# Adjacency product of scaled features, residual addition and layer normalisation

A Trainium2 kernel in raw Bass, and a series of changes to it. Each change is traced through the code, then its result is given.

The kernel forms sixteen groups of 512 output rows, and each group streams sixteen adjacency tiles from HBM through a ring of four `raw` slots. The scalar engine copies a tile into `a_hi`, which is F32R, the vector engine writes the remainder into `a_lo`, and the tensor engine accumulates three products per chunk of `h_hi`, `h_lo`, `a_hi` and `a_lo` into one of two PSUM banks of `sums`. During the next group the finished bank is copied to `yT`, transposed into `turned`, added to `x_sb` and normalised, and its rows are then stored. In the first group the features are also loaded, scaled by the weights and split into `h_hi` and `h_lo`. Counting semaphores order the engines against one another: `tile_loaded`, `hi_made`, `lo_made` and `tile_used` guard the ring, and `sums_copied`, `sums_turned`, `vec_step`, `var_made`, `root_made`, `rows_made` and `rows_stored` guard the tail of a group.

## The reference

~~~python
import numpy as np
import jax
import jax.numpy as jnp
def _softmax(x, axis=-1):
    return jax.nn.softmax(x, axis=axis)
def _gelu(x):
    return jax.nn.gelu(x, approximate=True)
def _silu(x):
    return jax.nn.silu(x)
def _sigmoid(x):
    return jax.nn.sigmoid(x)
def _layernorm(x, axis=-1, eps=1e-05):
    m = jnp.mean(x, axis=axis, keepdims=True)
    v = jnp.var(x, axis=axis, keepdims=True)
    return (x - m) / jnp.sqrt(v + eps)
def _scatter_add(tgt, idx, src, axis=0):
    return tgt.at[idx].add(src)
def _segment_sum(src, seg, n):
    return jax.ops.segment_sum(src, seg, n)
kernel_name = 'mk_adj_resnorm_d1_adj_r2_49085e'
def setup_inputs(seed: int=0):
    np.random.seed(seed)
    _w = jnp.asarray
    def _rec_inputs():
        import jax
        import jax.numpy as jnp
        _gk = jax.random.key(seed)
        x = -0.0006008 + 1.001 * jax.random.normal(jax.random.fold_in(_gk, 1), (8192, 128), jnp.float32)
        _a = jax.random.bernoulli(jax.random.fold_in(_gk, 2), 0.000976562, (8192, 8192))
        _a = jnp.logical_or(_a, jnp.eye(8192, dtype=bool))
        _af = _a.astype(jnp.float32)
        _af = _af * jax.random.uniform(jax.random.fold_in(_gk, 3), (8192, 8192), jnp.float32, 0.05, 1)
        adj = _af
        return (x, adj)
    x, adj = _rec_inputs()
    def _L0_gnn_setup():
        import jax, jax.numpy as jnp
        import numpy as np
        N = 5000
        F = 128
        key = jax.random.key(seed)
        k1, k2 = jax.random.split(key)
        x = jax.random.normal(k1, (N, F), dtype=jnp.float32)
        A = jax.random.uniform(k2, (N, N), dtype=jnp.float32)
        W = jnp.ones((F,), dtype=jnp.float32)
        return {'input': x, 'A': A, 'W': W}
    _L0_gnn_all = _L0_gnn_setup()
    _L0_gnn_in = {k: v for k, v in _L0_gnn_all.items() if k in ('W',)}
    del _L0_gnn_all
    return {'x': x, 'adj': adj, 'L0_gnn_W': _L0_gnn_in['W']}
def reference(x, adj, L0_gnn_W):
    import jax
    import jax.numpy as jnp
    def _L0_gnn_ref(input, A, W):
        import jax, jax.numpy as jnp
        import numpy as np
        N = 5000
        F = 128
        hidden = input * W
        return A @ hidden
    x = _layernorm(x + _L0_gnn_ref(x, adj, L0_gnn_W), axis=-1)
    return x
_drawn_inputs = setup_inputs
def setup_inputs(seed=0):
    import zlib
    import numpy as np
    out = dict(_drawn_inputs(seed))
    spreads = {'L0_gnn_W': (1.0, 0.2)}
    factors = {}
    for name, (base, spread) in spreads.items():
        noise = np.random.default_rng([zlib.crc32(name.encode()), seed]).standard_normal(out[name].shape)
        drawn = base * np.exp(spread * noise) if base else spread * noise
        out[name] = jnp.asarray(drawn.astype(out[name].dtype))
    for name, factor in factors.items():
        out[name] = (out[name] * factor).astype(out[name].dtype)
    return out
~~~

## The kernel

This version passes the check below.

~~~python
from contextlib import ExitStack
import concourse.bass as bass
from concourse import mybir
F32 = mybir.dt.float32
F32R = mybir.dt.float32r
ALU = mybir.AluOpType
ACT = mybir.ActivationFunctionType
P = 128
ROWS = 512
CHUNKS = 4
RING = 4
EPS = 1e-5
COPY_AFTER = 3
TURN_AFTER = 1
STATS_AFTER = 6
SQRT_AFTER = 8
NORM_AFTER = 10
STORE_AFTER = 15
def resnorm_program(nc, x, adj, w, ident, out):
    _, NC, F = x.shape
    TILES = adj.shape[0]
    TPG = NC // CHUNKS
    GROUPS = TILES // TPG
    BLOCKS = ROWS // P
    LAPS = TPG // RING
    assert F == P and TPG % RING == 0 and GROUPS * ROWS == NC * P
    with ExitStack() as ctx:
        def sb(name, shape, dt=F32):
            return ctx.enter_context(nc.sbuf_tensor(name, shape, dt))
        def sem(name):
            return ctx.enter_context(nc.semaphore(name))
        x_sb = sb("x_sb", [P, NC, F])
        h_hi = sb("h_hi", [P, NC, F], F32R)
        h_lo = sb("h_lo", [P, NC, F], F32R)
        h_full = sb("h_full", [P, 2, CHUNKS, F])
        w_sb = sb("w_sb", [P, F])
        ident_sb = sb("ident_sb", [P, P])
        raw = sb("raw", [P, RING, CHUNKS, ROWS])
        a_hi = sb("a_hi", [P, RING, CHUNKS, ROWS], F32R)
        a_lo = sb("a_lo", [P, RING, CHUNKS, ROWS], F32R)
        yT = sb("yT", [P, ROWS])
        z = sb("z", [P, BLOCKS, F])
        stats = sb("stats", [P, BLOCKS, 6])
        mean = sb("mean", [P, BLOCKS])
        gap = sb("gap", [P, BLOCKS])
        within = sb("within", [P, BLOCKS])
        var = sb("var", [P, BLOCKS])
        root = sb("root", [P, BLOCKS])
        rstd0 = sb("rstd0", [P, BLOCKS])
        newton = sb("newton", [P, BLOCKS])
        rstd = sb("rstd", [P, BLOCKS])
        o_sb = sb("o_sb", [P, BLOCKS, F])
        sums = ctx.enter_context(nc.psum_tensor("sums", [P, 2, ROWS], F32))
        turned = ctx.enter_context(nc.psum_tensor("turned", [P, BLOCKS, F], F32))
        consts_loaded = sem("consts_loaded")
        x_loaded = [sem(f"x_loaded{i}") for i in range(2)]
        tile_loaded = [sem(f"tile_loaded{s}") for s in range(RING)]
        h_made = sem("h_made")
        h_hi_made = sem("h_hi_made")
        h_lo_made = sem("h_lo_made")
        hi_made = sem("hi_made")
        lo_made = sem("lo_made")
        tile_used = sem("tile_used")
        sums_copied = sem("sums_copied")
        sums_turned = sem("sums_turned")
        z_made = sem("z_made")
        vec_step = sem("vec_step")
        var_made = sem("var_made")
        root_made = sem("root_made")
        rows_made = sem("rows_made")
        rows_stored = sem("rows_stored")
        STATS_STEPS = 1 + BLOCKS + 6
        VEC_STEPS = STATS_STEPS + 5
        block = ctx.enter_context(nc.Block())
        @block.sync
        def _(sp):
            def load(g, k):
                slot = k % RING
                sp.dma_start(raw[:, slot], adj[g * TPG + k]).then_inc(tile_loaded[slot], 16)
            def store(g):
                sp.wait_ge(rows_made, (g + 1) * BLOCKS)
                sp.dma_start(out[g], o_sb[:, :, :]).then_inc(rows_stored, 16)
            sp.dma_start(w_sb[:, :], w[:, :].to_broadcast([P, F])).then_inc(consts_loaded, 16)
            sp.dma_start(ident_sb[:, :], ident).then_inc(consts_loaded, 16)
            for k in range(TPG):
                cs = slice(k * CHUNKS, (k + 1) * CHUNKS)
                if k >= 2:
                    sp.wait_ge(h_made, k - 1)
                sp.dma_start(x_sb[:, cs], x[:, cs]).then_inc(x_loaded[k % 2], 16)
                if k >= RING:
                    sp.wait_ge(lo_made, k - RING + 1)
                load(0, k)
            with sp.Fori(1, GROUPS) as g:
                for k in range(TPG):
                    sp.wait_ge(lo_made, g * TPG + (k - RING + 1))
                    load(g, k)
                store(g - 1)
            store(GROUPS - 1)
            sp.wait_ge(rows_stored, 16 * GROUPS)
        @block.scalar
        def _(act):
            def split_tile(g, k):
                slot = k % RING
                act.wait_ge(tile_loaded[slot], (g * LAPS + (k // RING + 1)) * 16)
                if not (isinstance(g, int) and g == 0 and k < RING):
                    act.wait_ge(tile_used, g * TPG + (k - RING + 1))
                act.activation(a_hi[:, slot], raw[:, slot], ACT.Copy).then_inc(hi_made, 1)
            def copy_sums(g, bank):
                act.wait_ge(tile_used, (g + 1) * TPG)
                act.activation(yT[:, :], sums[:, bank], ACT.Copy).then_inc(sums_copied, 1)
            def take_root(g):
                act.wait_ge(var_made, g + 1)
                act.activation(root[:, :], var[:, :], ACT.Sqrt).then_inc(root_made, 1)
            for k in range(TPG):
                cs = slice(k * CHUNKS, (k + 1) * CHUNKS)
                act.wait_ge(h_made, k + 1)
                act.activation(h_hi[:, cs], h_full[:, k % 2], ACT.Copy).then_inc(h_hi_made, 1)
                split_tile(0, k)
            with act.Fori(1, GROUPS) as g:
                for k in range(TPG):
                    split_tile(g, k)
                    if k == COPY_AFTER:
                        copy_sums(g - 1, (g - 1) % 2)
                    if k == SQRT_AFTER:
                        take_root(g - 1)
            copy_sums(GROUPS - 1, (GROUPS - 1) % 2)
            take_root(GROUPS - 1)
        @block.gpsimd
        def _(pool):
            for k in range(TPG):
                cs = slice(k * CHUNKS, (k + 1) * CHUNKS)
                pool.wait_ge(h_hi_made, k + 1)
                pool.tensor_tensor(h_lo[:, cs], h_full[:, k % 2], h_hi[:, cs].bitcast(F32),
                                   ALU.subtract).then_inc(h_lo_made, 1)
        @block.vector
        def _(vec):
            def split_tile(g, k):
                slot = k % RING
                vec.wait_ge(hi_made, g * TPG + (k + 1))
                vec.tensor_tensor(a_lo[:, slot], raw[:, slot], a_hi[:, slot].bitcast(F32),
                                  ALU.subtract).then_inc(lo_made, 1)
            def residual_and_stats(g):
                done = g * VEC_STEPS
                vec.wait_ge(sums_turned, g + 1)
                vec.tensor_tensor(z[:, :, :], turned[:, :, :], x_sb[:, bass.ds(g * BLOCKS, BLOCKS)],
                                  ALU.add).then_inc(vec_step, 1)
                vec.wait_ge(vec_step, done + 1)
                for b in range(BLOCKS):
                    vec.bn_stats(stats[:, b], z[:, b]).then_inc(vec_step, 1)
                vec.wait_ge(vec_step, done + (1 + BLOCKS))
                vec.tensor_tensor(mean[:, :], stats[:, :, 1], stats[:, :, 4], ALU.add).then_inc(vec_step, 1)
                vec.tensor_tensor(gap[:, :], stats[:, :, 1], stats[:, :, 4], ALU.subtract).then_inc(vec_step, 1)
                vec.tensor_tensor(within[:, :], stats[:, :, 2], stats[:, :, 5], ALU.add).then_inc(vec_step, 1)
                vec.wait_ge(vec_step, done + (4 + BLOCKS))
                vec.tensor_scalar(mean[:, :], mean[:, :], 0.5, None, ALU.mult).then_inc(vec_step, 1)
                vec.tensor_tensor(gap[:, :], gap[:, :], gap[:, :], ALU.mult).then_inc(vec_step, 1)
                vec.tensor_scalar(within[:, :], within[:, :], 1.0 / F, EPS, ALU.mult, ALU.add)\
                   .then_inc(vec_step, 1)
                vec.wait_ge(vec_step, done + (7 + BLOCKS))
                vec.scalar_tensor_tensor(out=var[:, :], in0=gap[:, :], scalar=0.25, in1=within[:, :],
                                         op0=ALU.mult, op1=ALU.add).then_inc(var_made, 1)
            def normalise(g):
                done = g * VEC_STEPS + STATS_STEPS
                vec.wait_ge(root_made, g + 1)
                vec.reciprocal(rstd0[:, :], root[:, :]).then_inc(vec_step, 1)
                vec.wait_ge(vec_step, done + 1)
                vec.tensor_tensor(newton[:, :], rstd0[:, :], rstd0[:, :], ALU.mult).then_inc(vec_step, 1)
                vec.wait_ge(vec_step, done + 2)
                vec.tensor_tensor(newton[:, :], newton[:, :], var[:, :], ALU.mult).then_inc(vec_step, 1)
                vec.wait_ge(vec_step, done + 3)
                vec.tensor_scalar(newton[:, :], newton[:, :], -0.5, 1.5, ALU.mult, ALU.add)\
                   .then_inc(vec_step, 1)
                vec.wait_ge(vec_step, done + 4)
                vec.tensor_tensor(rstd[:, :], rstd0[:, :], newton[:, :], ALU.mult).then_inc(vec_step, 1)
                vec.wait_ge(vec_step, done + 5)
                if not (isinstance(g, int) and g == 0):
                    vec.wait_ge(rows_stored, g * 16)
                for b in range(BLOCKS):
                    vec.tensor_scalar(o_sb[:, b], z[:, b], mean[:, b:b + 1], rstd[:, b:b + 1],
                                      ALU.subtract, ALU.mult).then_inc(rows_made, 1)
            def hidden(k):
                cs = slice(k * CHUNKS, (k + 1) * CHUNKS)
                vec.wait_ge(x_loaded[k % 2], 16 * (k // 2 + 1))
                if k >= 2:
                    vec.wait_ge(h_lo_made, k - 1)
                vec.tensor_tensor(h_full[:, k % 2], x_sb[:, cs],
                                  w_sb[:, :].unsqueeze(1).to_broadcast([P, CHUNKS, F]),
                                  ALU.mult).then_inc(h_made, 1)
            vec.wait_ge(consts_loaded, 32)
            hidden(0)
            for k in range(TPG):
                if k + 1 < TPG:
                    hidden(k + 1)
                split_tile(0, k)
            with vec.Fori(1, GROUPS) as g:
                for k in range(TPG):
                    split_tile(g, k)
                    if k == STATS_AFTER:
                        residual_and_stats(g - 1)
                    if k == NORM_AFTER:
                        normalise(g - 1)
            residual_and_stats(GROUPS - 1)
            normalise(GROUPS - 1)
        @block.tensor
        def _(pe):
            def products(g, k, bank):
                slot = k % RING
                pe.wait_ge(hi_made, g * TPG + (k + 1))
                for c in range(CHUNKS):
                    pe.matmul(sums[:, bank], h_hi[:, k * CHUNKS + c], a_hi[:, slot, c],
                              start=(k == 0 and c == 0), stop=False)
                    pe.matmul(sums[:, bank], h_lo[:, k * CHUNKS + c], a_hi[:, slot, c],
                              start=False, stop=False)
                pe.wait_ge(lo_made, g * TPG + (k + 1))
                for c in range(CHUNKS):
                    mm = pe.matmul(sums[:, bank], h_hi[:, k * CHUNKS + c], a_lo[:, slot, c],
                                   start=False, stop=(k == TPG - 1 and c == CHUNKS - 1))
                mm.then_inc(tile_used, 1)
            def turn(g):
                pe.wait_ge(sums_copied, g + 1)
                for b in range(BLOCKS):
                    t = pe.transpose(turned[:, b], yT[:, b * P:(b + 1) * P], ident_sb[:, :])
                t.then_inc(sums_turned, 1)
            for k in range(TPG):
                pe.wait_ge(h_lo_made, k + 1)
                products(0, k, 0)
            pe.wait_ge(consts_loaded, 32)
            with pe.Fori(1, GROUPS) as g:
                for k in range(TPG):
                    products(g, k, g % 2)
                    if k == TURN_AFTER:
                        turn(g - 1)
            turn(GROUPS - 1)
def kernel(x, adj, L0_gnn_W):
    import numpy as np
    import concourse.bacc as bacc
    from concourse.bass_utils import run_bass_kernel_spmd
    n, f = x.shape
    groups, chunks = n // ROWS, n // P
    arrays = {
        "x_l": np.ascontiguousarray(np.asarray(x).reshape(chunks, P, f).transpose(1, 0, 2)),
        "adj_l": np.ascontiguousarray(
            np.asarray(adj).reshape(groups, ROWS, chunks // CHUNKS, CHUNKS, P).transpose(0, 2, 4, 3, 1)
        ).reshape(groups * chunks // CHUNKS, P, CHUNKS, ROWS),
        "w_l": np.asarray(L0_gnn_W).reshape(1, f),
        "ident_l": np.eye(P, dtype=np.float32),
    }
    nc = bacc.Bacc("TRN2", target_bir_lowering=False, num_devices=1)
    aps = [nc.dram_tensor(name, a.shape, F32, kind="ExternalInput").ap() for name, a in arrays.items()]
    out = nc.dram_tensor("out_l", [groups, P, ROWS // P, f], F32, kind="ExternalOutput").ap()
    resnorm_program(nc, *aps, out)
    r = run_bass_kernel_spmd(nc, [arrays], core_ids=[0])
    return r.results[0]["out_l"].transpose(0, 2, 1, 3).reshape(n, f)
~~~

## The check

Each version is built for the chip and then run in the instruction-level simulator with its race detector on. The run must end, and the outputs must be finite and agree with the reference within bounds. A version can fail by a data race (a PSUM bank conflict among them), a semaphore race, a deadlock, NaN or inf, wrong values, a read of memory that it has not written, or a refusal by the build. The simulator fills memory that was never written with NaN and refuses most reads of bytes that still belong to an earlier tile.

## Change 1, to the kernel above

~~~diff
--- before.py
+++ after.py
@@ -30,8 +30,8 @@
         def sem(name):
             return ctx.enter_context(nc.semaphore(name))
         x_sb = sb("x_sb", [P, NC, F])
-        h_hi = sb("h_hi", [P, NC, F], F32R)
-        h_lo = sb("h_lo", [P, NC, F], F32R)
+        h_hi = sb("h_hi", [P, NC, F])
+        h_lo = sb("h_lo", [P, NC, F])
         h_full = sb("h_full", [P, 2, CHUNKS, F])
         w_sb = sb("w_sb", [P, F])
         ident_sb = sb("ident_sb", [P, P])
@@ -88,11 +88,11 @@
                     sp.wait_ge(h_made, k - 1)
                 sp.dma_start(x_sb[:, cs], x[:, cs]).then_inc(x_loaded[k % 2], 16)
                 if k >= RING:
-                    sp.wait_ge(lo_made, k - RING + 1)
+                    sp.wait_ge(tile_used, k - RING + 1)
                 load(0, k)
             with sp.Fori(1, GROUPS) as g:
                 for k in range(TPG):
-                    sp.wait_ge(lo_made, g * TPG + (k - RING + 1))
+                    sp.wait_ge(tile_used, g * TPG + (k - RING + 1))
                     load(g, k)
                 store(g - 1)
             store(GROUPS - 1)
@@ -207,14 +207,10 @@
                 slot = k % RING
                 pe.wait_ge(hi_made, g * TPG + (k + 1))
                 for c in range(CHUNKS):
-                    pe.matmul(sums[:, bank], h_hi[:, k * CHUNKS + c], a_hi[:, slot, c],
-                              start=(k == 0 and c == 0), stop=False)
-                    pe.matmul(sums[:, bank], h_lo[:, k * CHUNKS + c], a_hi[:, slot, c],
-                              start=False, stop=False)
+                    pe.wait_ge(lo_made, g * TPG + (k + 1)) if c==0 else None
+                    mm = pe.matmul(sums[:, bank], h_hi[:, k * CHUNKS + c], raw[:, slot, c],
+                              start=(k == 0 and c == 0), stop=(k == TPG - 1 and c == CHUNKS - 1))
                 pe.wait_ge(lo_made, g * TPG + (k + 1))
-                for c in range(CHUNKS):
-                    mm = pe.matmul(sums[:, bank], h_hi[:, k * CHUNKS + c], a_lo[:, slot, c],
-                                   start=False, stop=(k == TPG - 1 and c == CHUNKS - 1))
                 mm.then_inc(tile_used, 1)
             def turn(g):
                 pe.wait_ge(sums_copied, g + 1)
~~~

The change declares `h_hi` and `h_lo` as F32, replaces the three matmuls per chunk by one of `h_hi` with `raw`, issued after a wait on `lo_made`, and makes the loads wait on `tile_used`. Two things are to be checked: whether `tile_used` implies that every reader of a `raw` slot has finished before its reload, and whether the single product gives `sums` the needed accuracy.

Three engines read a slot of `raw`: the scalar engine copying to `a_hi`, the vector engine in `split_tile`, and the tensor engine in the new matmul. For tile t, counted over all groups, the tensor engine waits for `hi_made` >= t+1 and, at `c==0`, for `lo_made` >= t+1, so both other readers are done before its first matmul. `mm` is the matmul with c = 3 and carries the increment of `tile_used`. The Trainium skill (TensorE: Matmul & The Clock Gate) states that matmuls end in program order, so t+1 increments cover all four. The load of tile t+4 waits for exactly `tile_used` >= t+1, and so does the rewrite of `a_hi`. Neither wait looks forward.

`h_hi` is now F32 and `ACT.Copy` fills it from the F32 buffer `h_full`, so it holds all of h and `h_lo` is zero. `raw` is F32 too, so the types match and one product carries both whole factors. The 64 matmuls of a group, 16 tiles of 4 chunks, add into one bank, with `start` only at `k == 0 and c == 0`.

Verdict: it passes the check.

Result: the version passed the check.

## Change 2, on top of change 1

~~~diff
--- before.py
+++ after.py
@@ -207,7 +207,6 @@
                 slot = k % RING
                 pe.wait_ge(hi_made, g * TPG + (k + 1))
                 for c in range(CHUNKS):
-                    pe.wait_ge(lo_made, g * TPG + (k + 1)) if c==0 else None
                     mm = pe.matmul(sums[:, bank], h_hi[:, k * CHUNKS + c], raw[:, slot, c],
                               start=(k == 0 and c == 0), stop=(k == TPG - 1 and c == CHUNKS - 1))
                 pe.wait_ge(lo_made, g * TPG + (k + 1))
~~~

The change removes the wait on `lo_made` that stood in front of the first matmul of `products`, and keeps the one that stands after the loop. Two things are to be checked: whether the wait on `hi_made` suffices for the matmul to read `raw`, and whether `tile_used` still implies that the vector engine has finished with the `raw` and `a_hi` slots before they are rewritten.

For tile t, counted over all groups, the scalar engine waits on `tile_loaded[slot]`, copies `raw` to `a_hi` and raises `hi_made` to t+1. A matmul behind `hi_made` >= t+1 therefore finds the tile landed, and the vector engine's read does not conflict with it. The first place holds.

`mm.then_inc(tile_used, 1)` belongs to the matmul with c = 3, issued before the remaining `lo_made` wait. So `tile_used` = t+1 implies only `lo_made` >= t, from the preceding call. First-group loads also wait on `h_made` >= k-1, hence on `hidden(k - 2)`, queued behind `split_tile(0, k - 4)`; the Trainium skill (PSUM — Partial Sum Buffer) calls the VectorE queue a strict FIFO. The last such wait, 14 at k = 15, reaches `hidden(13)`, which precedes `split_tile(0, 12)`.

`load(1, 0)` adds only `tile_used` >= 13. Tile 12's matmuls can give that while `split_tile(0, 12)` still reads slot 0, so the DMA overwrites `raw` under the read. Rewrites of `a_hi` wait for the reload, so the load meets the gap first.

Verdict: it fails with a data race.

Result: the version failed with a data race.

~~~text
RaceCondition: Single-core race (core 0)
WRITE(raw) without proper synchronization with prior op READ(raw) which is DVE instruction #27, but this WRITE is only synchronized with DVE instructions through #26. The current op is SDMA packets on HWDGE queue of SP (qSPDynamicHW) engines 0,1,2,3,4,5,6,7,8,9,10,11,12,13,14,15 (#34 on engine 0).
Prior Instruction I-569 : DVE TensorTensor wait:S[hi_made]>=13 out=[dt.float32r@a_lo_set:[[8192, 128], [1, 2048]]] in=[dt.float32@raw_set:[[8192, 128], [1, 2048]], dt.float32@a_hi_set:[[8192, 128], [1, 2048]]] op=AluOpType.subtract  update:S[lo_made]++1
[cut]
~~~

## Change 3, on top of change 1

~~~diff
--- before.py
+++ after.py
@@ -88,6 +88,7 @@
                     sp.wait_ge(h_made, k - 1)
                 sp.dma_start(x_sb[:, cs], x[:, cs]).then_inc(x_loaded[k % 2], 16)
                 if k >= RING:
+                    sp.wait_ge(lo_made, k - RING + 1)
                     sp.wait_ge(tile_used, k - RING + 1)
                 load(0, k)
             with sp.Fori(1, GROUPS) as g:
@@ -207,7 +208,6 @@
                 slot = k % RING
                 pe.wait_ge(hi_made, g * TPG + (k + 1))
                 for c in range(CHUNKS):
-                    pe.wait_ge(lo_made, g * TPG + (k + 1)) if c==0 else None
                     mm = pe.matmul(sums[:, bank], h_hi[:, k * CHUNKS + c], raw[:, slot, c],
                               start=(k == 0 and c == 0), stop=(k == TPG - 1 and c == CHUNKS - 1))
                 pe.wait_ge(lo_made, g * TPG + (k + 1))
~~~

The change removes the wait on `lo_made` in front of the matmuls in `products` and adds one before the first group's loads from tile `RING` on. Two things are to be checked: whether the first group's `raw` and `a_hi` slots are rewritten only after `split_tile` on the vector engine has read them, and whether the same holds for the loads inside the sync engine's `Fori`.

In the first group the load of tile k now waits for `lo_made` >= k-3, which is the increment of `split_tile(0, k - 4)`, the previous user of that slot. `tile_used` >= k-3 covers the tensor engine's reads. The scalar engine rewrites `a_hi` only after `tile_loaded` reports that same load, so it too follows the vector engine's read. The first place holds, and its last wait, at k = 15, is for `lo_made` >= 12, which covers `split_tile(0, 11)`.

Inside the `Fori` a load waits only for `tile_used`. That increment sits on the matmul with c = 3, issued after `hi_made` but ahead of the same call's `lo_made` wait. For tile 12 the tensor engine has seen `hi_made` >= 13 and, from the call before, `lo_made` >= 12.

`load(1, 0)` needs `tile_used` >= 13, and tile 12's matmuls can supply it before the vector engine has finished `split_tile(0, 12)`. Both concern slot 0, since 12 % 4 = 0. No line orders that read of `raw` before the DMA's write, so the two race.

Verdict: it fails with a data race.

Result: the version failed with a data race.

~~~text
RaceCondition: Single-core race (core 0)
WRITE(raw) without proper synchronization with prior op READ(raw) which is DVE instruction #27, but this WRITE is only synchronized with DVE instructions through #26. The current op is SDMA packets on HWDGE queue of SP (qSPDynamicHW) engines 0,1,2,3,4,5,6,7,8,9,10,11,12,13,14,15 (#34 on engine 0).
Prior Instruction I-581 : DVE TensorTensor wait:S[hi_made]>=13 out=[dt.float32r@a_lo_set:[[8192, 128], [1, 2048]]] in=[dt.float32@raw_set:[[8192, 128], [1, 2048]], dt.float32@a_hi_set:[[8192, 128], [1, 2048]]] op=AluOpType.subtract  update:S[lo_made]++1
[cut]
~~~

## Change 4, on top of change 1

~~~diff
--- before.py
+++ after.py
@@ -92,6 +92,7 @@
                 load(0, k)
             with sp.Fori(1, GROUPS) as g:
                 for k in range(TPG):
+                    sp.wait_ge(lo_made, g * TPG + (k - RING + 1))
                     sp.wait_ge(tile_used, g * TPG + (k - RING + 1))
                     load(g, k)
                 store(g - 1)
@@ -207,7 +208,6 @@
                 slot = k % RING
                 pe.wait_ge(hi_made, g * TPG + (k + 1))
                 for c in range(CHUNKS):
-                    pe.wait_ge(lo_made, g * TPG + (k + 1)) if c==0 else None
                     mm = pe.matmul(sums[:, bank], h_hi[:, k * CHUNKS + c], raw[:, slot, c],
                               start=(k == 0 and c == 0), stop=(k == TPG - 1 and c == CHUNKS - 1))
                 pe.wait_ge(lo_made, g * TPG + (k + 1))
~~~

The change removes the wait on `lo_made` in front of the matmuls in `products` and adds one before each load inside the sync engine's `Fori`. Two things are to be checked: whether the loads inside the `Fori` follow every read of their `raw` slot, and whether the first group's loads from tile `RING` on, which wait on `tile_used`, follow the vector engine's read of theirs.

For tile t, counted over all groups, a load inside the `Fori` waits for `lo_made` >= t-3 and `tile_used` >= t-3. The first count means that `split_tile` of tile t-4 has finished on the vector engine, which itself waited on `hi_made`, so the scalar engine's copy is done as well. The second is the increment on that tile's last matmul. All three readers of the slot precede the DMA, and tile t-4 never needs load t, so the waits can be met.

In the first group the load of tile k follows `sp.wait_ge(h_made, k - 1)`. That count includes `hidden(k - 2)`, which the vector loop issues after `split_tile(0, k - 4)`. The Trainium skill (PSUM — Partial Sum Buffer) describes the VectorE queue as a strict FIFO, so the earlier split's read is over. At k = 4 this is `hidden(2)` behind `split_tile(0, 0)`, and at k = 15 `hidden(13)` behind `split_tile(0, 11)`. `tile_used` >= k-3 covers the matmuls. Each rewrite of `a_hi` waits on `tile_loaded`, so it comes after these loads.

Verdict: it passes the check.

Result: the version passed the check.
